# A change to a kernel

A Trainium2 kernel in Tile. Each change is traced through the code before it is run; then its result is given, and at the end why.

## The inputs

From the reference program:

~~~python
kernel_name = 'mk_sandwich_d2_jaxref_r8_917bb6'
~~~

The reference program's inputs, by name, type and shape:

~~~text
L0_attn_x: float32 [2, 1024, 256]
L0_attn_wq_codes: float32 [256, 2048]
L0_attn_wq_scales: float32 [8, 2048]
L0_attn_bq: float32 [2048]
L0_attn_wk_codes: float32 [256, 2048]
L0_attn_wk_scales: float32 [8, 2048]
L0_attn_bk: float32 [2048]
L0_attn_wv_codes: float32 [256, 2048]
L0_attn_wv_scales: float32 [8, 2048]
L0_attn_bv: float32 [2048]
L0_attn_wo_codes: float32 [2048, 256]
L0_attn_wo_scales: float32 [64, 256]
L0_attn_bo: float32 [256]
L0_ffn_gate_w: float32 [704, 256]
L0_ffn_up_w: float32 [704, 256]
L0_ffn_down_w: float32 [256, 704]
L0_ffn_gate_s: float32 [704]
L0_ffn_up_s: float32 [704]
L0_ffn_down_s: float32 [256]
L1_attn_w_attn: float32 [256, 768]
L1_attn_b_attn: float32 [768]
L1_attn_w_proj: float32 [256, 256]
L1_attn_b_proj: float32 [256]
L1_ffn_gate_w: float32 [16, 256]
L1_ffn_Wg: float32 [16, 256, 128]
L1_ffn_Wu: float32 [16, 256, 128]
L1_ffn_Wd: float32 [16, 128, 256]
L1_ffn_sWg: float32 [256, 256]
L1_ffn_sWu: float32 [256, 256]
L1_ffn_sWd: float32 [256, 256]
~~~

## The kernel

This version passes the check below. Parts that the changes do not touch are left out, as marked.

~~~python
import math
from contextlib import ExitStack
import concourse.bass as bass
import concourse.tile as tile
from concourse import mybir
from concourse.masks import make_identity
F32 = mybir.dt.float32
F16 = mybir.dt.float16
BF16 = mybir.dt.bfloat16
I32 = mybir.dt.int32
AF = mybir.ActivationFunctionType
ALU = mybir.AluOpType
AX = mybir.AxisListType
PSUM = bass.MemoryType.PSUM
DRAM = bass.MemoryType.DRAM
P = 128
B, T, D = 2, 1024, 256
NT = T // P
H0, HD0 = 16, 128
INTER = 704
NI = 6
H1, HD1 = 16, 16
E, IM, TOPK = 16, 128, 8
# ... lines 24 to 29 left out
class Net:
# ... lines 31 to 34 left out
    def rstd(self, var, eps, w):
        nc, sp = self.nc, self.small
# ... lines 37 to 43 left out
        t = sp.tile([P, NT], F32, name="rs_t")[:, :n]
        for _ in range(3):
            nc.vector.scalar_tensor_tensor(t, y, -0.5, y, op0=ALU.mult, op1=ALU.mult)
            nc.vector.tensor_mul(t, t, v)
            nc.vector.scalar_tensor_tensor(y, t, 1.5, y, op0=ALU.add, op1=ALU.mult)
        return y
    def stats(self, src, n):
        nc, sp = self.nc, self.small
        mv = sp.tile([P, NT, 2], F32, name="ln_mv")
        for i in range(n):
            st = sp.tile([P, 6], F32, name="ln_st")
            nc.vector.bn_stats(st, src(i))
            nc.vector.bn_aggr(mv[:, i, :], st)
        r = self.rstd(mv[:, :n, 1], EPS, n)
# ... lines 58 to 96 stand in the diff
            nc.vector.tensor_scalar(
# ... lines 98 to 109 stand in the diff
        nc.vector.scalar_tensor_tensor(dst_lo, src, scale, dst_hi, op0=ALU.mult, op1=ALU.subtract)
    def setup(self, ctx):
        nc, tc = self.nc, self.tc
        self.const = ctx.enter_context(tc.tile_pool(name="const", bufs=1))
        self.small = ctx.enter_context(tc.tile_pool(name="small", bufs=4))
        self.work = ctx.enter_context(tc.tile_pool(name="work", bufs=1))
        self.dram = ctx.enter_context(tc.tile_pool(name="dram", bufs=2, space=DRAM))
        self.pss = ctx.enter_context(tc.tile_pool(name="pss", bufs=2, space=PSUM))
        self.psa = ctx.enter_context(tc.tile_pool(name="psa", bufs=2, space=PSUM))
        self.psp = ctx.enter_context(tc.tile_pool(name="psp", bufs=2, space=PSUM))
        c = self.const
        self.ident_f = c.tile([P, P], F32, name="ident32")
# ... lines 122 to 127 stand in the diff
        self.pre = {}
        todo = []
        for name, src, scale in (("wa", self.wa_in, WS1), ("wp", self.wp_in, WS1), ("eg", self.eg_in, WSM),
                                 ("eu", self.eu_in, WSM), ("ed", self.ed_in, WSM)):
            n = src.shape[1]
            d = self.dram.tile([P, 2, n], F16, name="pre_" + name, bufs=1)
# ... lines 134 to 141 stand in the diff
                todo.append(f)
        return todo
    def l0_setup(self):
# ... lines 145 to 147 left out
        self.bv16 = c.tile([P, 2, H0], F16, name="bv16")
# ... lines 149 to 151 left out
        s = self.work.tile([8, 256], F32, name="sel_f", tag="w_s")
# ... lines 153 to 158 left out
        self.wg = {}
    def l0_dequant(self, dst, codes, sc):
        nc = self.nc
        ps = self.psp.tile([P, 512], F32, name="psp")
        for k in range(2):
            nc.tensor.matmul(ps[:, 256 * k : 256 * k + 256], self.sel[:, k * P : (k + 1) * P],
                             sc, start=True, stop=True)
        nc.vector.tensor_mul(dst, codes, ps.rearrange("p (k f) -> p k f", k=2))
# ... lines 167 to 175 stand in the diff
        cs = w.tile([P, 2, 3, 256], F32, name="w_c")
        ss = w.tile([8, 3, 256], F32, name="w_s")
        sb = w.tile([8, 3, 256], BF16, name="w_b")
        nc.sync.dma_start(cs, self.wqkv_c[pair].rearrange("k p n f -> p k n f"))
        nc.sync.dma_start(ss, self.wqkv_s[pair])
        nc.vector.tensor_copy(sb, ss)
        for n, dst in enumerate((g["k"], g["q"], g["v"])):
            self.l0_dequant(dst[:, :, sl], cs[:, :, n, :], sb[:, n, :])
    def l0_wo(self, pair):
        nc, w = self.nc, self.work
# ... lines 186 to 188 left out
        nc.sync.dma_start(cs, self.wo_c[pair * 256 : pair * 256 + 256, :].rearrange("(k p) f -> p k f", p=P))
        nc.sync.dma_start(ss, self.wo_s[pair * 8 : pair * 8 + 8, :])
        nc.vector.tensor_copy(sb, ss)
        n = 2 * (pair % 2)
        self.l0_dequant(self.wg[pair // 2]["o"][:, n : n + 2, :], cs, sb)
    def l0_bias(self):
        nc = self.nc
        ps = self.psp.tile([P, 512], F32, name="psp")
        for h in range(H0):
# ... lines 198 to 209 stand in the diff
        h = st["h"]
        g, hs = self.wg[h // 4], slice((h % 4) * P, (h % 4) * P + P)
        w, bias, dst = ((g["q"], self.bqkv[:, 0, h : h + 1], st["q"]), (g["k"], self.bqkv[:, 1, h : h + 1], st["k"]))[which]
        ps = self.psp.tile([P, 512], F32, name="psp")
# ... lines 214 to 220 stand in the diff
                                       op0=ALU.add, op1=ALU.subtract)
    def l0_v(self, st, t4):
        nc = self.nc
        h = st["h"]
# ... lines 225 to 235 stand in the diff
        sl = slice(4 * t4, 4 * t4 + 4)
        nc.scalar.copy(v[:, 0, sl, :], pv)
        nc.vector.tensor_sub(v[:, 1, sl, :], pv, v[:, 0, sl, :])
    def l0_soft(self, st, qt):
        nc = self.nc
        q, k = st["q"], st["k"]
        ps = self.pss.tile([P, T], F32, name="pss")
        qs = slice(qt * P, (qt + 1) * P)
        order = [(0, 0, 0), (0, 1, 0), (0, 0, 1), (0, 1, 1), (1, 0, 0), (1, 0, 1)]
        for a, bb, c in order:
            sl = slice(c * 512, c * 512 + 512)
            nc.tensor.matmul(ps[:, sl], q[:, a, qs], k[:, bb, sl],
# ... lines 248 to 250 left out
        nc.vector.reduce_max(nm, ps, axis=AX.X)
        nb = self.small.tile([P, 1], F32, name="nb")
        nc.vector.tensor_scalar(nb, nm, -sc, LN64, op0=ALU.mult, op1=ALU.add)
        e = self.new_e()
        ch = st["ch"][qt // 4]
        nc.scalar.activation(e, ps, AF.Exp, bias=nb, scale=sc, accum_out=ch["sum"][:, qt % 4 : qt % 4 + 1])
        hl = self.new_hl().rearrange("p (a k) -> p a k", a=2)
        nc.scalar.copy(hl[:, 0, :], e)
        if qt % 8 in (1, 4, 7):
            nc.vector.tensor_sub(hl[:, 1, :], e, hl[:, 0, :])
        else:
            nc.gpsimd.tensor_sub(hl[:, 1, :], e, hl[:, 0, :])
# ... lines 263 to 269 stand in the diff
            nc.vector.reciprocal(s, s)
            rd = self.dram.tile([4, P], F32, name="rd", bufs=4)
            nc.sync.dma_start(rd.rearrange("t p -> p t"), s)
            nc.sync.dma_start(ch["r"], rd.rearrange("t p -> (t p)").unsqueeze(0).to_broadcast([P, 512]))
    def l0_av(self, st, c, part):
        nc = self.nc
        ch = st["ch"][c // 2]
        if c % 2 == 0 and part == 0:
            ch["ps"] = self.psa.tile([P, 512], F32, name="psa")
        o = (c % 2) * 256
        ps, PT, v = ch["ps"][:, o : o + 256], st["PT"][c], st["v"]
        for kt in range(4 * part, 4 * part + 4):
            for n, (a, bb) in enumerate(((0, 0), (0, 1), (1, 0))):
                nc.tensor.matmul(ps, v[:, a, kt, :], PT[:, 8 * bb + kt, :],
                                 start=(kt == 0 and n == 0), stop=(kt == 7 and n == 2))
        if part == 1 and c % 2 == 1:
            t = self.work.tile([P, 512], F32, name="ot", bufs=1)
            nc.vector.tensor_mul(t, ch["ps"], ch["r"])
            OT = st["OT"]
            h4 = st["h"] % 4
            sl = slice(c // 2 * 512, c // 2 * 512 + 512)
            nc.scalar.copy(OT[:, h4, 0, sl], t)
            nc.gpsimd.tensor_sub(OT[:, h4, 1, sl], t, OT[:, h4, 0, sl])
    def l0_out(self, st, g, t2):
        nc = self.nc
        OT, y = st["OT"], self.l0_y
        ps = self.psp.tile([P, 512], F32, name="psp")
        for i in range(2):
            t = 2 * t2 + i
            for h4 in range(4):
                for j in range(2):
                    nc.tensor.matmul(ps[:, 256 * i : 256 * i + 256], OT[:, h4, j, t * P : (t + 1) * P],
                                     self.wg[g]["o"][:, h4, :],
                                     start=(h4 == 0 and j == 0), stop=(h4 == 3 and j == 1))
        pv = ps.rearrange("p (t f) -> p t f", t=2)
        y = y[t2 // 2]
        t2 = (t2, t2 % 2)
        ys = y[:, 2 * t2[1] : 2 * t2[1] + 2, :]
        if g == 0:
            nc.vector.tensor_scalar(ys, pv, 1.0 / 64, None, op0=ALU.mult)
        else:
            nc.vector.scalar_tensor_tensor(ys, pv, 1.0 / 64, ys, op0=ALU.mult, op1=ALU.add)
# ... lines 312 to 331 stand in the diff
            if h % 4 == 0:
                st["OT"] = self.l0p.tile([P, 4, 2, T], F16, name="OT", bufs=1)
            else:
                st["OT"] = heads[-1]["OT"]
            heads.append(st)
# ... lines 337 to 355 left out
        todo, out_todo = [], []
        for s in range(n + 12):
            if s < n:
                b, h, qt = steps[s]
# ... lines 360 to 367 left out
            if 0 <= a < n:
                b, h, qt = steps[a]
                self.l0_av(heads[a // 8], qt // 2, qt % 2)
                if h % 4 == 3 and qt == 7:
# ... lines 372 to 375 left out
                    out_todo = [lambda g=h // 4, t2=t2, st=heads[a // 8]: self.l0_out(st, g, t2) for t2 in range(4)]
            if s < n:
                if qt_of(s) == 1 and s // 8 + 1 < n // 8:
                    todo = proj_pieces(s // 8 + 1)
                if todo:
                    todo.pop(0)()
            if out_todo and not (h == H0 - 1 and s % 2 and s < n):
                out_todo.pop(0)()
            filler(s)
    def ffn_weights(self):
        nc, c = self.nc, self.ffp
        self.fg = c.tile([P, 2, INTER], BF16, name="fg")
        self.fu = c.tile([P, 2, INTER], BF16, name="fu")
# ... lines 389 to 399 stand in the diff
                nc.sync.dma_start(t[:r, sl], self.fdT[(3 * k + i) * P : (3 * k + i) * P + r, :])
                nc.gpsimd.tensor_copy(self.fd[:r, 3 * k + i, :], t[:r, sl])
        gs = c.tile([P, NI], F32, name="gs")
        us = c.tile([P, NI], F32, name="us")
        for src, dst in ((self.gate_s, gs), (self.up_s, us)):
            nc.sync.dma_start(dst[:, 0:5], src[0 : 5 * P].rearrange("(k p) -> p k", p=P))
            nc.sync.dma_start(dst[0:64, 5:6], src[5 * P : INTER].unsqueeze(1))
        self.gh = c.tile([P, NI], F32, name="gh")
        self.gu = c.tile([P, NI], F32, name="gu")
        for rows, cols in ((P, slice(0, 5)), (64, slice(5, 6))):
            nc.vector.tensor_scalar(self.gh[:rows, cols], gs[:rows, cols], 0.5, None, op0=ALU.mult)
            nc.vector.scalar_tensor_tensor(self.gu[:rows, cols], gs[:rows, cols], 8.0, us[:rows, cols],
                                           op0=ALU.mult, op1=ALU.mult)
        self.ds_bc = c.tile([P, D], F32, name="ds_bc")
        nc.sync.dma_start(self.ds_bc, self.down_s.unsqueeze(0).to_broadcast([P, D]))
        nc.vector.tensor_scalar(self.ds_bc, self.ds_bc, 1.0 / 16, None, op0=ALU.mult)
# ... lines 416 to 437 stand in the diff
            nc.scalar.activation(th, pg, AF.Tanh, scale=self.gh[:rows, i : i + 1])
            nc.vector.scalar_tensor_tensor(th, th, 1.0, pg, op0=ALU.add, op1=ALU.mult)
            nc.vector.scalar_tensor_tensor(th, pu, self.gu[:rows, i : i + 1], th, op0=ALU.mult, op1=ALU.mult)
            h = st["h"]
            nc.scalar.copy(h[:rows, i, 0, :], th)
            nc.gpsimd.tensor_sub(h[:rows, i, 1, :], th, h[:rows, i, 0, :])
        def down(c):
            if c % 2 == 0:
                st["y"] = self.new_y()
            ps = self.psp.tile([P, 512], F32, name="psp")
            for t in range(2):
                for i in range(NI):
                    rows = P if i < 5 else 64
                    for j in range(2):
                        nc.tensor.matmul(ps[:, 256 * t : 256 * t + 256],
                                         st["h"][:rows, i, j, t * P : (t + 1) * P], self.fd[:rows, i, :],
                                         start=(i == 0 and j == 0), stop=(i == NI - 1 and j == 1))
            pv = ps.rearrange("p (t f) -> p t f", t=2)
            t2 = c % 2
# ... lines 457 to 464 stand in the diff
        return todo
    def l1_weights(self):
        nc, p, c = self.nc, self.work, self.const
        self.wa16 = p.tile([P, 2, 2, 3 * D], F16, name="wa16", tag="w_c")
        self.wp16 = p.tile([P, 2, 2, D], F16, name="wp16", tag="w_s")
        for src, dst in ((self.pre["wa"], self.wa16), (self.pre["wp"], self.wp16)):
            nc.sync.dma_start(dst.rearrange("p a k f -> p a (k f)"), src)
        bqk = c.tile([P, 4], F32, name="bqk")
        nc.sync.dma_start(bqk, self.ba[0 : 2 * D].rearrange("(m p) -> p m", p=P))
        nc.vector.tensor_scalar(bqk, bqk, WS1, None, op0=ALU.mult)
        self.bqk = bqk
        bv = c.tile([P, 2], F32, name="l1_bv")
        nc.sync.dma_start(bv, self.ba[2 * D : 3 * D].rearrange("(m p) -> p m", p=P))
        bv16 = c.tile([P, 2, 2], F16, name="l1_bv16")
        self.split_w(bv16[:, 0, :], bv16[:, 1, :], bv, WS1)
        ps = self.psp.tile([P, 512], F32, name="psp")
        n = 0
        for k in range(2):
            for a, w in ((0, 0), (0, 1), (1, 0)):
# ... lines 484 to 497 stand in the diff
        self.mask = c.tile([P, P], BF16, name="mask")
# ... lines 499 to 550 stand in the diff
            pv = ps.rearrange("p (t h d) -> p t h d", t=4, h=8)
# ... lines 552 to 559 stand in the diff
        units = []
        for i in range(NT):
            if i < 4:
# ... lines 563 to 566 left out
        sums, ys, live = {}, {}, {}
        def soft(u):
            i, hs = units[u]
            if hs[0] == 0:
                sums[i] = self.small.tile([P, 8], F32, name="l1_sum", bufs=3)
            nh, w = len(hs), (i + 1) * P
            ps = self.pss.tile([P, T], F32, name="pss")
            pv = ps.rearrange("p (n k) -> p n k", n=nh)[:, :, :w]
            for n, h in enumerate(hs):
# ... lines 576 to 583 stand in the diff
            nm = self.small.tile([P, 2], F32, name="l1_nm")
            nc.vector.reduce_max(nm[:, :nh], pv, axis=AX.X)
            nb = self.small.tile([P, 2], F32, name="l1_nb")
            nc.vector.tensor_scalar(nb[:, :nh], nm[:, :nh], -sc, LN64, op0=ALU.mult, op1=ALU.add)
            e = self.new_e()
            ev = e[:, : nh * w].rearrange("p (n k) -> p n k", n=nh)
            for n, h in enumerate(hs):
                nc.scalar.activation(ev[:, n, :], pv[:, n, :], AF.Exp, bias=nb[:, n : n + 1], scale=sc,
                                     accum_out=sums[i][:, h : h + 1])
            hl = self.new_hl()
            hv = hl[:, : 2 * nh * w].rearrange("p (a x) -> p a x", a=2)
# ... lines 595 to 605 left out
            PT = live["PT"][:, 16 * (u % 2) : 16 * (u % 2) + 16, :]
            nc.sync.dma_start_transpose(out=PT[:, : 2 * nh * (i + 1), :], in_=hl[:, : 2 * nh * w])
            live[u] = PT
        def av(u):
            i, hs = units[u]
            PT = live.pop(u)
# ... lines 612 to 616 left out
            for n, h in enumerate(hs):
                for kt in range(n1):
                    last = h == 7 and kt == i
# ... lines 620 to 625 left out
        def fin(i):
# ... lines 627 to 633 left out
            hl = self.small.tile([P, 2, P], F16, name="l1_yhl", bufs=2)
            nc.scalar.copy(hl[:, 0, :], yf)
            nc.gpsimd.tensor_sub(hl[:, 1, :], yf, hl[:, 0, :])
            if m == 0:
                dst = yT[:, :, i * P : (i + 1) * P]
            else:
                dst = self.small.tile([P, 2, P], F16, name="l1_yT1", bufs=2)
# ... lines 641 to 644 left out
        todo = []
        for u in range(len(units) + LAG):
            def f(u=u):
                if u < len(units):
                    soft(u)
                if u >= LAG:
                    av(u - LAG)
            todo.append(f)
        return todo
    def l1_proj(self, b, i, yT):
# ... lines 655 to 657 left out
        for kt in range(2):
            for a, w in ((0, 0), (0, 1), (1, 0)):
                nc.tensor.matmul(pp[:, :D], yT[kt][:, a, :], self.wp16[:, w, kt, :],
                                 start=(n == 0), stop=(n == 5))
                n += 1
        if i % 4 == 0:
            self.l1_yl = self.new_y()
# ... lines 665 to 671 stand in the diff
        self.eu = c.tile([P, 2, NE, 2, P], F16, name="eu")
        self.rg = c.tile([P, 2, 2, E], F16, name="rg")
        t = p.tile([P, 2, E], F32, name="rg_st", bufs=1)
# ... lines 675 to 677 left out
        nc.sync.dma_start(self.eu.rearrange("p a e k f -> p a (e k f)"), self.pre["eu"])
    def moe(self, b, ne):
# ... lines 680 to 693 stand in the diff
                                         start=(n == 0), stop=(n == 5))
                        n += 1
            sg = p.tile([P, 4, E], F32, name="sg", bufs=1)
            sgf = sg.rearrange("p t e -> p (t e)")
            nc.scalar.activation(sgf, ps[:, : 4 * E], AF.Tanh, scale=0.5 / WSM)
            nc.vector.tensor_scalar(sgf, sgf, 0.5, 0.5, op0=ALU.mult, op1=ALU.add)
            m8 = p.tile([P, 4, TOPK], F32, name="m8", bufs=1)
            rest = p.tile([P, 4, E], F32, name="rest", bufs=1)
            for t in range(4):
                nc.vector.max(out=m8[:, t, :], in_=sg[:, t, :])
                nc.vector.match_replace(out=rest[:, t, :], in_to_replace=m8[:, t, :], in_values=sg[:, t, :],
                                        imm_value=0.0)
            nc.vector.tensor_sub(sg, sg, rest)
            s = p.tile([P, 4], F32, name="s8", bufs=1)
            nc.vector.tensor_reduce(s, m8, axis=AX.X, op=ALU.add)
            nc.vector.tensor_scalar(s, s, 1e-6, None, op0=ALU.add)
            nc.vector.reciprocal(s, s)
            for t in range(4):
                nc.vector.tensor_scalar(sg[:, t, :], sg[:, t, :], s[:, t : t + 1], 2.5,
                                        op0=ALU.mult, op1=ALU.mult)
# ... lines 714 to 720 stand in the diff
            st["d", hf] = d
        def comb(c, g):
            d = st["d", c // 2]
            cb = p.tile([P, 2, 256], F32, name="cb", bufs=3)
            o = (c % 2) * 256
# ... lines 726 to 733 stand in the diff
                ps = self.pss.tile([P, T], F32, name="pss").rearrange("p (n f) -> p n f", n=2)
            for i in range(ne):
                for o, w in ((0, self.eg), (256, self.eu)):
                    n = 0
                    for kt in range(2):
                        for a, x in ((0, 0), (0, 1), (1, 0)):
                            nc.tensor.matmul(ps[:, i, o : o + 256], w[:, a, e0 + i, kt, :], xT[:, 2 * x + kt, sl],
# ... lines 741 to 743 left out
            if ne == 1:
                th = p.tile([P, 1, 256], F32, name="m_t", bufs=3)
                h = p.tile([P, 2, 1, 256], F16, name="m_h", bufs=3)
# ... lines 747 to 751 left out
            nc.vector.scalar_tensor_tensor(th, pu, 1.0 / 16, th, op0=ALU.mult, op1=ALU.mult)
            if e0 < E:
                g = e0 // 2
                nc.gpsimd.tensor_mul(th, th, st["cb", c, g][:, e0 % 2 : e0 % 2 + ne, :])
            nc.scalar.copy(h[:, 0, :, :], th)
# ... lines 757 to 759 left out
        def down(c, e):
            if e == 0:
                st["py", c] = self.psa.tile([P, 512], F32, name="psa")
                for z in range(2):
                    nc.tensor.matmul(st["py", c][:, 256 * z : 256 * z + 256], self.zero[:, :P], self.zero,
# ... lines 765 to 771 stand in the diff
            for t in range(2):
                for a, w in ((0, 0), (0, 1), (1, 0)):
                    nc.tensor.matmul(py[:, 256 * t : 256 * t + 256], h[:, a, t * P : (t + 1) * P],
                                     st["wd"][:, w, e % 2, :], start=False,
                                     stop=(e == NE - 1 and t == 1 and a == 1), skip_group_check=True)
            if e == NE - 1:
                if c % 2 == 0:
                    st["y"] = self.new_y()
                y = st["y"]
                t2 = c % 2
# ... lines 782 to 788 stand in the diff
        for n in range(len(seq) + LAG):
            def f(n=n):
                if n < len(seq):
                    c, e = seq[n]
                    if c % 2 == 0 and e == 0:
                        start(c // 2)
                        comb(c, 0)
                        comb(c, 1)
                    if e < 12 and e % 2 == 0:
                        comb(c, e // 2 + 2)
                    elif e in (12, 14) and c % 2 == 0:
                        comb(c + 1, e // 2 - 6)
                    unit(c, e, ne)
                if n >= LAG:
                    c, e = seq[n - LAG]
                    for i in range(ne):
                        down(c, e + i)
            todo.append(f)
# ... lines 807 to 813 stand in the diff
        nc, tc = self.nc, self.tc
# ... lines 815 to 822 stand in the diff
            def at(s, fs, step=1):
                for n, f in enumerate(fs):
                    side.setdefault(s + n * step, []).append(f)
            last = B * H0 * 8
            qkv, st = {}, {}
            at(30, [self.ffn_weights])
# ... lines 829 to 838 stand in the diff
            def weave(main, sides):
                pos = [0] * len(sides)
                for i, f in enumerate(main):
                    f()
                    for k, (fs, lo, hi) in enumerate(sides):
                        while pos[k] < len(fs) and (i + 1 - lo) * len(fs) >= (pos[k] + 1) * (hi - lo):
                            fs[pos[k]]()
                            pos[k] += 1
                for k, (fs, lo, hi) in enumerate(sides):
                    for f in fs[pos[k] :]:
                        f()
            yT = {}
            def attn(b, m):
                if m == 0:
# ... lines 853 to 871 stand in the diff
            if self.stop != "x4":
                self.dump()
def qt_of(s):
    return s % 8
def _lay_out(a):
    import numpy as np
    d = {"x_in": a["L0_attn_x"]}
    def heads(n, rows):
        w = [np.asarray(a[f"L0_attn_{k}_{n}"]) for k in ("wk", "wq", "wv")]
        return np.stack([x.reshape(rows, H0 // 2, 256) for x in w], 2).transpose(1, 0, 2, 3)
    d["wqkv_c"] = heads("codes", D).reshape(H0 // 2, 2, P, 3, 256)
    d["wqkv_s"] = heads("scales", 8)
    d["wo_c"], d["wo_s"], d["bo"] = a["L0_attn_wo_codes"], a["L0_attn_wo_scales"], a["L0_attn_bo"]
    d["bqkv_in"] = np.stack([np.asarray(a[f"L0_attn_{k}"]).reshape(H0, P) for k in ("bq", "bk", "bv")]).transpose(2, 0, 1)
    for n, k in (("fgT", "gate_w"), ("fuT", "up_w"), ("fdT", "down_w")):
        d[n] = np.asarray(a[f"L0_ffn_{k}"]).T
    for k in ("gate_s", "up_s", "down_s"):
# ... lines 889 to 896 stand in the diff
        s = np.asarray(a[f"L1_ffn_s{k}"]).reshape(D, 2, IM).transpose(1, 0, 2)
        d[n] = np.concatenate([w, s]).reshape(NE, 2, P, IM).transpose(2, 0, 1, 3).reshape(P, -1)
    w = np.concatenate([np.asarray(a["L1_ffn_Wd"]), np.asarray(a["L1_ffn_sWd"]).reshape(2, IM, D)])
    d["ed_in"] = w.transpose(1, 0, 2).reshape(P, -1)
    return {k: np.ascontiguousarray(v) for k, v in d.items()}
def kernel(**inputs):
# ... lines 903 to 906 left out
    for n, a in _lay_out(inputs).items():
        arrays[f"in_{n}"] = a
        args[n] = nc.dram_tensor(f"in_{n}", a.shape, mybir.dt.from_np(a.dtype), kind="ExternalInput").ap()
# ... lines 910 to 914 left out
~~~

## The check

Each version is built for the chip and then run in the instruction-level simulator with its race detector on. The run must end, and the outputs must be finite and agree with the reference within bounds. A version can fail by a data race, a semaphore race, a deadlock, NaN or inf, wrong values, a read of memory that it has not written, or a refusal by the build. The simulator fills memory that was never written with NaN and refuses most reads of bytes that still belong to an earlier tile. Tile gives a tile its slot at its first write; tiles of one tag take their slots in the order in which the code first writes them, while other ready work may be reordered; a deadlock over slots is found when the kernel is built.

## Change 1, to the kernel above

~~~diff
--- before.py
+++ after.py
@@ -58,39 +58,48 @@
         return mv, r
     def rows(self, ap, half):
         return ap[half * 512 : half * 512 + 512, :].rearrange("(t p) d -> p t d", p=P)
-    def ln_T(self, b, half, xT):
+    def ln_T(self, layer, b, half, x):
         nc, sp = self.nc, self.work
-        x = sp.tile([P, 4, D], F32, name="xs", bufs=2)
-        nc.sync.dma_start(x, self.rows(self.x[b, half], 0))
+        xT = self.xT[layer, b, half] = sp.tile([P, 4, 512], F16, name="xT", bufs=4)
         mv, r = self.stats(lambda i: x[:, i, :], 4)
-        for i2 in range(2):
-            xn = sp.tile([P, 2, D], F32, name="ln_xn")
-            hl = sp.tile([P, 2, 2, D], F16, name="ln_hl")
-            for ii in range(2):
-                i = 2 * i2 + ii
-                nc.vector.tensor_scalar(
-                    xn[:, ii, :], x[:, i, :], mv[:, i, 0:1], r[:, i : i + 1],
-                    op0=ALU.subtract, op1=ALU.mult,
-                )
-            nc.scalar.copy(hl[:, :, 0, :], xn)
-            nc.gpsimd.tensor_sub(hl[:, :, 1, :], xn, hl[:, :, 0, :])
-            for ii in range(2):
-                t = 4 * half + 2 * i2 + ii
-                nc.sync.dma_start_transpose(
-                    out=xT[:, :, t * P : (t + 1) * P],
-                    in_=hl[:, ii, :, :].rearrange("p a d -> p (a d)"),
-                )
+        for i in range(4):
+            xn = sp.tile([P, D], F32, name="ln_xn", bufs=2)
+            hl = sp.tile([P, 2, D], F16, name="ln_hl", bufs=2)
+            nc.vector.tensor_scalar(xn, x[:, i, :], mv[:, i, 0:1], r[:, i : i + 1],
+                                    op0=ALU.subtract, op1=ALU.mult)
+            nc.scalar.copy(hl[:, 0, :], xn)
+            if layer == 0 and b == 0:
+                nc.vector.tensor_sub(hl[:, 1, :], xn, hl[:, 0, :])
+            else:
+                nc.gpsimd.tensor_sub(hl[:, 1, :], xn, hl[:, 0, :])
+            nc.sync.dma_start_transpose(out=xT[:, :, i * P : (i + 1) * P], in_=hl.rearrange("p a d -> p (a d)"))
+    def ln_first(self, b):
+        for half in range(2):
+            x = self.new_y()
+            self.nc.sync.dma_start(x, self.rows(self.x[b, half], 0))
+            self.ln_T(0, b, half, x)
     def new_y(self):
         return self.work.tile([P, 4, D], F32, name="y4", bufs=3)
+    def extra(self, pool, **n):
+        self.more = (pool, n)
+        self.turn = {}
+    def _new(self, name, shape, dtype, bufs):
+        pool, n = self.more
+        k = self.turn.get(name, 0)
+        self.turn[name] = k + 1
+        m = n.get(name, 0)
+        if k % (bufs + m) < bufs:
+            return self.work.tile(shape, dtype, name=name, bufs=bufs)
+        return pool.tile(shape, dtype, name=name, tag=name + "_x", bufs=m)
     def new_e(self):
-        return self.work.tile([P, T], F32, name="e", bufs=3)
+        return self._new("e", [P, T], F32, 3)
     def new_hl(self):
-        return self.work.tile([P, 2 * T], F16, name="hl", bufs=3)
+        return self._new("hl", [P, 2 * T], F16, 3)
     def new_PT(self):
-        return self.work.tile([P, 16, 256], F16, name="PT", bufs=3)
-    def ln_add(self, b, half, y, out=None):
+        return self._new("PT", [P, 16, 256], F16, 3)
+    def ln_add(self, layer, b, half, y):
         nc, sp = self.nc, self.work
-        x = sp.tile([P, 4, D], F32, name="xs", bufs=2)
+        x = sp.tile([P, 4, D], F32, name="xr", bufs=1)
         nc.sync.dma_start(x, self.rows(self.x[b, half], 0))
         mv, r = self.stats(lambda i: y[:, i, :], 4)
         for i in range(4):
@@ -98,12 +107,13 @@
                 y[:, i, :], y[:, i, :], mv[:, i, 0:1], r[:, i : i + 1],
                 op0=ALU.subtract, op1=ALU.mult,
             )
-        nc.gpsimd.tensor_add(y, y, x)
-        if out is None:
+            nc.gpsimd.tensor_add(y[:, i, :], y[:, i, :], x[:, i, :])
+        if layer < 3:
             self.x[b, half] = self.dram.tile([4 * P, D], F32, name="x_d", bufs=4)
             nc.sync.dma_start(self.rows(self.x[b, half], 0), y)
+            self.ln_T(layer + 1, b, half, y)
         else:
-            nc.sync.dma_start(self.rows(out[b], half), y)
+            nc.sync.dma_start(self.rows(self.out[b], half), y)
     def split_w(self, dst_hi, dst_lo, src, scale):
         nc = self.nc
         nc.scalar.activation(dst_hi, src, AF.Copy, scale=scale)
@@ -122,6 +132,7 @@
         make_identity(nc, self.ident_f)
         self.zero = c.tile([P, 256], BF16, name="zero")
         nc.gpsimd.memset(self.zero, 0.0)
+        self.xT = {}
         self.x = {(b, h): self.x_in[b, 512 * h : 512 * h + 512, :] for b in range(B) for h in range(2)}
     def presplit(self):
         nc = self.nc
@@ -134,8 +145,8 @@
             self.pre[name] = d
             for c in range(0, n, 512):
                 def f(src=src, d=d, c=c, scale=scale):
-                    t = self.work.tile([P, 512], F32, name="xs_w", tag="xs", bufs=2)
-                    hl = self.work.tile([P, 2, 512], F16, name="hl_w", tag="ln_hl")
+                    t = self.work.tile([P, 512], F32, name="st_w", tag="st")
+                    hl = self.work.tile([P, 2, 512], F16, name="hl_w")
                     nc.sync.dma_start(t, src[:, c : c + 512])
                     self.split_w(hl[:, 0, :], hl[:, 1, :], t, scale)
                     nc.sync.dma_start(d[:, :, c : c + 512], hl)
@@ -167,9 +178,11 @@
     def l0_weights(self, pair):
         nc, w = self.nc, self.work
         if pair % 2 == 0:
-            t = w.tile([P, 8, 512], BF16, name="wg", bufs=4)
-            g = dict(k=t[:, 0:2, :], q=t[:, 2:4, :], v=t[:, 4:6, :],
-                     o=t[:, 6:8, :].rearrange("p a (h f) -> p (a h) f", h=2))
+            pool, kw = (w, dict(tag="wg", bufs=6)) if pair < 6 else (self.l0p, dict(tag="wg_l", bufs=2))
+            t = pool.tile([P, 4, 512], BF16, name="wg_kq", **kw)
+            t2 = pool.tile([P, 4, 512], BF16, name="wg_vo", **kw)
+            g = dict(k=t[:, 0:2, :], q=t[:, 2:4, :], v=t2[:, 0:2, :],
+                     o=t2[:, 2:4, :].rearrange("p a (h f) -> p (a h) f", h=2))
             self.wg[pair // 2] = g
         g = self.wg[pair // 2]
         sl = slice((pair % 2) * 256, (pair % 2) * 256 + 256)
@@ -198,12 +211,11 @@
             for j in range(2):
                 nc.tensor.matmul(ps[0:1, 0:D], self.bv16[:, j, h : h + 1], self.wg[h // 4]["o"][:, h % 4, :],
                                  start=(h == 0 and j == 0), stop=(h == H0 - 1 and j == 1))
-        row = self.work.tile([1, D], F32, name="bo_row", tag="xs", bufs=2)
-        bo = self.work.tile([1, D], F32, name="bo_in_t", tag="xs", bufs=2)
+        bo = self.work.tile([1, D], F32, name="bo_in_t", tag="st")
         nc.sync.dma_start(bo, self.bo.unsqueeze(0))
-        nc.vector.tensor_add(row, bo, ps[0:1, 0:D])
+        nc.vector.tensor_add(bo, bo, ps[0:1, 0:D])
         d = self.dram.tile([1, D], F32, name="bo_d", bufs=1)
-        nc.sync.dma_start(d, row)
+        nc.sync.dma_start(d, bo)
         nc.sync.dma_start(self.bo_bc, d.to_broadcast([P, D]))
     def l0_qk(self, st, which, c):
         nc = self.nc
@@ -214,7 +226,7 @@
         sl = slice(c * 512, c * 512 + 512)
         for kt in range(2):
             for j in range(2):
-                nc.tensor.matmul(ps, w[:, kt, hs], st["xT"][:, 2 * j + kt, sl],
+                nc.tensor.matmul(ps, w[:, kt, hs], self.xT[0, st["b"], c][:, 2 * j + kt, :],
                                  start=(kt == 0 and j == 0), stop=(kt == 1 and j == 1))
         nc.scalar.activation(dst[:, 0, sl], ps, AF.Identity, bias=bias)
         nc.vector.scalar_tensor_tensor(dst[:, 1, sl], ps, bias, dst[:, 0, sl],
@@ -225,11 +237,10 @@
         v = st["v"]
         ps = self.psp.tile([P, 512], F32, name="psp")
         for i in range(4):
-            t = 4 * t4 + i
             for kt in range(2):
                 for j in range(2):
                     nc.tensor.matmul(ps[:, P * i : P * i + P],
-                                     st["xT"][:, 2 * j + kt, t * P : (t + 1) * P],
+                                     self.xT[0, st["b"], t4][:, 2 * j + kt, i * P : (i + 1) * P],
                                      self.wg[h // 4]["v"][:, kt, (h % 4) * P : (h % 4) * P + P],
                                      start=(kt == 0 and j == 0), stop=(kt == 1 and j == 1))
         pv = ps.rearrange("p (t f) -> p t f", t=4)
@@ -263,7 +274,7 @@
         qq = (qt % 2) * P
         if qt % 2 == 0:
             st["PT"].append(self.new_PT())
-        nc.sync.dma_start_transpose(out=st["PT"][qt // 2][:, :, qq : qq + P], in_=hl.rearrange("p a k -> p (a k)"))
+        self.mark = nc.sync.dma_start_transpose(out=st["PT"][qt // 2][:, :, qq : qq + P], in_=hl.rearrange("p a k -> p (a k)"))
         if qt % 4 == 3:
             s = self.small.tile([P, 4], F32, name="s64")
             nc.vector.tensor_scalar(s, ch["sum"], 1.0 / 64, None, op0=ALU.mult)
@@ -312,20 +323,15 @@
         if g == 3:
             nc.gpsimd.tensor_add(ys, ys, self.bo_bc.unsqueeze(1).to_broadcast([P, 2, D]))
         if g == 3 and t2[1] == 1:
-            self.ln_add(st["b"], t2[0] // 2, y)
+            self.ln_add(0, st["b"], t2[0] // 2, y)
     def l0_attn(self, filler):
         heads = []
         steps = [(b, h, qt) for b in range(B) for h in range(H0) for qt in range(8)]
         n = len(steps)
-        xTs = {}
-        def xT(b):
-            if b not in xTs:
-                xTs[b] = self.work.tile([P, 4, T], F16, name="xT", bufs=2)
-                for hf in range(2):
-                    self.ln_T(b, hf, xTs[b])
-            return xTs[b]
         def new_head(b, h):
-            st = dict(b=b, h=h, xT=xT(b), ch=[], PT=[])
+            if h == 0:
+                self.ln_first(b)
+            st = dict(b=b, h=h, ch=[], PT=[])
             st["q"] = self.l0p.tile([P, 2, T], F16, name="q", bufs=2)
             st["k"] = self.l0p.tile([P, 2, T], F16, name="k", bufs=2)
             st["v"] = self.work.tile([P, 2, 8, P], F16, name="v", bufs=2)
@@ -389,11 +395,11 @@
         self.fd = c.tile([P, NI, D], BF16, name="fd")
         for src, dst in ((self.fgT, self.fg), (self.fuT, self.fu)):
             for k in range(2):
-                t = self.work.tile([P, INTER], F32, name="ff_st", tag="xs", bufs=2)
+                t = self.work.tile([P, INTER], F32, name="ff_st", tag="st")
                 nc.sync.dma_start(t, src[k * P : (k + 1) * P, :])
                 nc.gpsimd.tensor_copy(dst[:, k, :], t)
         for k in range(2):
-            t = self.work.tile([P, 3 * D], F32, name="ff_st", tag="xs", bufs=2)
+            t = self.work.tile([P, 3 * D], F32, name="ff_st", tag="st")
             for i in range(3):
                 r = P if 3 * k + i < 5 else 64
                 sl = slice(i * D, i * D + D)
@@ -416,22 +422,18 @@
     def ffn(self, b):
         nc = self.nc
         st = {}
-        def start():
-            st["xT"] = self.work.tile([P, 4, T], F16, name="xT", bufs=2)
-            self.ln_T(b, 0, st["xT"])
-        def start2():
-            self.ln_T(b, 1, st["xT"])
         def gu(c, i):
             if i == 0:
                 st["h"] = self.ffw.tile([P, NI, 2, 256], F16, name="ff_h")
             rows = P if i < 5 else 64
-            sl = slice(c * 256, c * 256 + 256)
+            sl = slice((c % 2) * 256, (c % 2) * 256 + 256)
+            xT = self.xT[1, b, c // 2]
             isl = slice(i * P, i * P + rows)
             ps = self.psp.tile([P, 512], F32, name="psp")
             for o, w in ((0, self.fg), (256, self.fu)):
                 for kt in range(2):
                     for j in range(2):
-                        nc.tensor.matmul(ps[:rows, o : o + 256], w[:, kt, isl], st["xT"][:, 2 * j + kt, sl],
+                        nc.tensor.matmul(ps[:rows, o : o + 256], w[:, kt, isl], xT[:, 2 * j + kt, sl],
                                          start=(kt == 0 and j == 0), stop=(kt == 1 and j == 1))
             pg, pu = ps[:rows, 0:256], ps[:rows, 256:512]
             th = self.ffw.tile([P, 256], F32, name="ff_t", bufs=2)[:rows]
@@ -457,8 +459,8 @@
             nc.vector.tensor_mul(st["y"][:, 2 * t2 : 2 * t2 + 2, :], pv,
                                  self.ds_bc.unsqueeze(1).to_broadcast([P, 2, D]))
             if t2 == 1:
-                self.ln_add(b, c // 2, st["y"])
-        todo = [start, start2]
+                self.ln_add(1, b, c // 2, st["y"])
+        todo = []
         for c in range(4):
             todo += [lambda c=c, i=i: gu(c, i) for i in range(NI)]
             todo += [lambda c=c: down(c)]
@@ -484,14 +486,14 @@
                 nc.tensor.matmul(ps[0:1, 0:D], bv16[:, a, k : k + 1], self.wp16[:, w, k, :],
                                  start=(n == 0), stop=(n == 5))
                 n += 1
-        row = self.work.tile([1, D], F32, name="bp_row", tag="xs", bufs=2)
+        row = self.work.tile([1, D], F32, name="bp_row", tag="st")
         nc.sync.dma_start(row, self.bp.unsqueeze(0))
         nc.vector.scalar_tensor_tensor(row, ps[0:1, 0:D], 1.0 / (WS1 * WS1), row, op0=ALU.mult, op1=ALU.add)
         d = self.dram.tile([1, D], F32, name="bp_d", bufs=1)
         nc.sync.dma_start(d, row)
         self.bp_bc = c.tile([P, D], F32, name="bp_bc")
         nc.sync.dma_start(self.bp_bc, d.to_broadcast([P, D]))
-        m = self.work.tile([P, P], F32, name="mask_f", tag="xs", bufs=2)
+        m = self.work.tile([P, P], F32, name="mask_f", tag="st")
         nc.gpsimd.memset(m, 0.0)
         nc.gpsimd.affine_select(out=m, in_=m, pattern=[[-1, P]], compare_op=ALU.is_ge, fill=NEG,
                                 base=0, channel_multiplier=1)
@@ -499,52 +501,42 @@
         nc.vector.tensor_copy(self.mask, m)
         self.ident = c.tile([P, P], BF16, name="ident")
         nc.vector.tensor_copy(self.ident, self.ident_f)
-    def l1_start(self, b, hf):
-        if hf == 0:
-            self.l1_xT = self.work.tile([P, 4, T], F16, name="xT", bufs=2)
-        self.ln_T(b, hf, self.l1_xT)
     def l1_qkv(self, b, m):
         nc, p = self.nc, self.work
         st = {}
         def qk(which, c):
+            n = "qk"[which]
             if c == 0:
-                st["sq"] = p.tile([P, 2, T], F16, name="l1_sq", tag="e", bufs=3)
-                n = "qs" if which == 0 else "ks"
-                st[n] = p.tile([P, 4, T], F16, name=n, tag="wg", bufs=4)
-                st["d"] = self.dram.tile([3, P, T], F16, name="l1_d", bufs=2)
-            xT, sq, d = self.l1_xT, st["sq"], st["d"]
+                st["d" + n] = self.dram.tile([2, 2, 3, 64, 512], F16, name="l1_d", bufs=4)
+            sq = p.tile([P, 2, 512], F16, name="l1_sq", tag="hl_w", bufs=1)
+            st[n, c] = p.tile([P, 4, 512], F16, name="l1_" + n, tag="wg", bufs=6)
+            d = st["d" + n][c]
             ps = self.psp.tile([P, 512], F32, name="psp")
             col = which * D + m * P
-            sl = slice(c * 512, c * 512 + 512)
-            n = 0
+            k = 0
             for kt in range(2):
                 for w, x in ((0, 0), (0, 1), (1, 0)):
-                    nc.tensor.matmul(ps, self.wa16[:, w, kt, col : col + P], xT[:, 2 * x + kt, sl],
-                                     start=(n == 0), stop=(n == 5))
-                    n += 1
+                    nc.tensor.matmul(ps, self.wa16[:, w, kt, col : col + P], self.xT[2, b, c][:, 2 * x + kt, :],
+                                     start=(k == 0), stop=(k == 5))
+                    k += 1
             bias = self.bqk[:, 2 * which + m : 2 * which + m + 1]
-            nc.scalar.activation(sq[:, 0, sl], ps, AF.Identity, bias=bias)
-            nc.vector.scalar_tensor_tensor(sq[:, 1, sl], ps, bias, sq[:, 0, sl], op0=ALU.add, op1=ALU.subtract)
-            if c == 1:
-                parts = (0, 1, 0) if which == 0 else (0, 0, 1)
-                dst = st["qs"] if which == 0 else st["ks"]
-                for i, a in enumerate(parts):
-                    nc.sync.dma_start(d[i], sq[:, a, :])
-                for g in range(2):
-                    for i in range(3):
-                        r0 = 64 * g + 16 * i
-                        nc.sync.dma_start(dst[r0 : r0 + 16, :, :],
-                                          d[i, 64 * g : 64 * g + 64, :].rearrange("(j r) t -> r j t", r=16))
+            nc.scalar.activation(sq[:, 0, :], ps, AF.Identity, bias=bias)
+            nc.vector.scalar_tensor_tensor(sq[:, 1, :], ps, bias, sq[:, 0, :], op0=ALU.add, op1=ALU.subtract)
+            for i, a in enumerate((0, 1, 0) if which == 0 else (0, 0, 1)):
+                nc.sync.dma_start(d[:, i, :, :], sq[:, a, :])
+            for g in range(2):
+                nc.sync.dma_start(
+                    st[n, c][64 * g : 64 * g + 48, :, :],
+                    d[g].rearrange("i (r j) t -> (i r) j t", j=4))
         def vv(t4):
             if t4 == 0:
                 st["v"] = p.tile([P, 8, 8, 32], F16, name="v1", tag="v", bufs=2)
             ps = self.psp.tile([P, 512], F32, name="psp")
             for i in range(4):
-                t = 4 * t4 + i
                 n = 0
                 for kt in range(2):
                     for x, w in ((0, 0), (0, 1), (1, 0)):
-                        nc.tensor.matmul(ps[:, P * i : P * i + P], self.l1_xT[:, 2 * x + kt, t * P : (t + 1) * P],
+                        nc.tensor.matmul(ps[:, P * i : P * i + P], self.xT[2, b, t4][:, 2 * x + kt, i * P : (i + 1) * P],
                                          self.wa16[:, w, kt, 2 * D + m * P : 2 * D + m * P + P],
                                          start=(n == 0), stop=(n == 5))
                         n += 1
@@ -552,8 +544,10 @@
             v = st["v"][:, 4 * t4 : 4 * t4 + 4, :, :]
             nc.scalar.copy(v[:, :, :, 0:16], pv)
             nc.vector.tensor_sub(v[:, :, :, 16:32], pv, v[:, :, :, 0:16])
-        todo = [lambda which=which, c=c: qk(which, c) for which in range(2) for c in range(2)]
-        todo += [lambda t4=t4: vv(t4) for t4 in range(2)]
+        todo = []
+        for c in range(2):
+            todo += [lambda which=which, c=c: qk(which, c) for which in (1, 0)]
+            todo.append(lambda c=c: vv(c))
         return todo, st
     def l1_attn(self, b, m, st, yT):
         nc, p = self.nc, self.work
@@ -576,8 +570,8 @@
                 r0, j = 64 * (h // 4), h % 4
                 for k0 in range(0, w, 512):
                     k1 = min(k0 + 512, w)
-                    nc.tensor.matmul(pv[:, n, k0:k1], st["qs"][r0 : r0 + 48, j, i * P : (i + 1) * P],
-                                     st["ks"][r0 : r0 + 48, j, k0:k1], start=True, stop=(k1 != w),
+                    nc.tensor.matmul(pv[:, n, k0:k1], st["q", i // 4][r0 : r0 + 48, j, (i % 4) * P : (i % 4 + 1) * P],
+                                     st["k", k0 // 512][r0 : r0 + 48, j, 0 : k1 - k0], start=True, stop=(k1 != w),
                                      skip_group_check=True)
                 nc.tensor.matmul(pv[:, n, w - P : w], self.ident, self.mask, start=False, stop=True,
                                  skip_group_check=True)
@@ -665,7 +659,7 @@
         nc.vector.scalar_tensor_tensor(self.l1_yl[:, i % 4, :], pp[:, :D], 1.0 / (WS1 * WS1), self.bp_bc,
                                        op0=ALU.mult, op1=ALU.add)
         if i % 4 == 3:
-            self.ln_add(b, i // 4, self.l1_yl)
+            self.ln_add(2, b, i // 4, self.l1_yl)
     def moe_weights(self):
         nc, c, p = self.nc, self.moec, self.moep
         self.eg = c.tile([P, 2, NE, 2, P], F16, name="eg")
@@ -680,14 +674,11 @@
         nc, p = self.nc, self.moep
         st = {}
         def start(hf):
-            if hf == 0:
-                st["xT"] = self.work.tile([P, 4, T], F16, name="xT", bufs=2)
-            xT = st["xT"]
-            self.ln_T(b, hf, xT)
+            xT = self.xT[3, b, hf]
             ps = self.psp.tile([P, 512], F32, name="psp")
             for t in range(4):
                 n = 0
-                tok = slice((4 * hf + t) * P, (4 * hf + t + 1) * P)
+                tok = slice(t * P, (t + 1) * P)
                 for kt in range(2):
                     for x, w in ((0, 0), (0, 1), (1, 0)):
                         nc.tensor.matmul(ps[:, E * t : E * t + E], xT[:, 2 * x + kt, tok], self.rg[:, w, kt, :],
@@ -714,7 +705,7 @@
             pt = self.psp.tile([P, 512], F32, name="psp")
             for t in range(4):
                 nc.tensor.transpose(pt[:E, t * P : (t + 1) * P], sg[:, t, :], self.ident_f)
-            cT = self.work.tile([E, 512], F32, name="cT", tag="xs", bufs=2)
+            cT = self.work.tile([E, 512], F32, name="cT", tag="st")
             nc.vector.tensor_copy(cT, pt[:E, :])
             d = self.dram.tile([E, 512], F32, name="cT_d", bufs=2)
             nc.sync.dma_start(d, cT)
@@ -726,8 +717,8 @@
             nc.sync.dma_start(cb, d[2 * g : 2 * g + 2, o : o + 256].unsqueeze(0).to_broadcast([P, 2, 256]))
             st["cb", c, g] = cb
         def unit(c, e0, ne):
-            xT = st["xT"]
-            sl = slice(c * 256, c * 256 + 256)
+            xT = self.xT[3, b, c // 2]
+            sl = slice((c % 2) * 256, (c % 2) * 256 + 256)
             if ne == 1:
                 ps = self.psp.tile([P, 512], F32, name="psp").rearrange("p (n f) -> p n f", n=1)
             else:
@@ -765,7 +756,7 @@
                                      start=(z == 0), stop=False, skip_group_check=True)
             py = st["py", c]
             if e % 2 == 0:
-                st["wd"] = p.tile([P, 2, 2, D], F16, name="wd", bufs=3)
+                st["wd"] = p.tile([P, 2, 2, D], F16, name="wd", bufs=2)
                 nc.sync.dma_start(st["wd"].rearrange("p a e f -> p a (e f)"),
                                   self.pre["ed"][:, :, e * D : (e + 2) * D])
             h = st.pop(("h", c, e))
@@ -782,7 +773,7 @@
                 nc.vector.tensor_scalar(y[:, 2 * t2 : 2 * t2 + 2, :], py.rearrange("p (t f) -> p t f", t=2),
                                         1.0 / (512 * WSM), None, op0=ALU.mult)
                 if t2 == 1:
-                    self.ln_add(b, c // 2, y, out=self.out)
+                    self.ln_add(3, b, c // 2, y)
         seq = [(c, e) for c in range(4) for e in range(0, NE, ne)]
         LAG = 2
         todo = []
@@ -807,7 +798,7 @@
         return todo
     def dump(self):
         for (b, h), ap in self.x.items():
-            t = self.work.tile([P, 4, D], F32, name="xs", bufs=2)
+            t = self.new_y()
             self.nc.sync.dma_start(t, self.rows(ap, 0))
             self.nc.sync.dma_start(self.rows(self.out[b], h), t)
     def run(self):
@@ -815,8 +806,10 @@
         with ExitStack() as ctx:
             self.setup(ctx)
             right = ctx.enter_context(ExitStack())
-            self.l0p = right.enter_context(tc.tile_pool(name="l0p", bufs=2, side="right"))
             self.ffp = right.enter_context(tc.tile_pool(name="ffp", bufs=1, side="right"))
+            l0 = right.enter_context(ExitStack())
+            self.l0p = l0.enter_context(tc.tile_pool(name="l0p", bufs=2, side="right"))
+            self.extra(None)
             self.ffw = self.ffp
             self.l0_setup()
             side = {}
@@ -829,10 +822,15 @@
             at(34, self.presplit(), 2)
             at(last // 2 + 18, self.ffn(0), 2)
             at(last - 60, [self.l1_weights])
-            at(last - 40, [lambda: self.l1_start(0, 0), lambda: self.l1_start(0, 1)], 4)
             qkv[0, 0], st[0, 0] = self.l1_qkv(0, 0)
             at(last - 12, qkv[0, 0], 2)
-            self.l0_attn(lambda s: [f() for f in side.pop(s, [])])
+            def filler(s):
+                fs = side.pop(s, [])
+                if fs:
+                    with tc.issue_after(self.mark.ins if hasattr(self.mark, "ins") else self.mark):
+                        for f in fs:
+                            f()
+            self.l0_attn(filler)
             for s in sorted(side):
                 for f in side[s]:
                     f()
@@ -853,19 +851,23 @@
                     yT[b] = self.work.tile([P, 2, T], F16, name="l1_yT", bufs=1)
                 return self.l1_attn(b, m, st[b, m], yT[b])
             def free_right():
+                self.extra(None)
                 right.close()
                 self.moec = ctx.enter_context(tc.tile_pool(name="moec", bufs=1, side="right"))
                 self.moep = ctx.enter_context(tc.tile_pool(name="moep", bufs=2, side="right"))
                 self.moe_weights()
+                self.extra(self.moep, hl=1)
+            l0.close()
+            l1x = right.enter_context(tc.tile_pool(name="l1x", bufs=1, side="right"))
+            self.extra(l1x, e=2, hl=3, PT=2)
             qkv[0, 1], st[0, 1] = self.l1_qkv(0, 1)
-            weave(attn(0, 0), [(self.ffn(1), 0, 44), (qkv[0, 1], 30, 48)])
+            weave(attn(0, 0), [(self.ffn(1), 0, 44), (qkv[0, 1], 24, 40)])
             free_right()
             qkv[1, 0], st[1, 0] = self.l1_qkv(1, 0)
             qkv[1, 1], st[1, 1] = self.l1_qkv(1, 1)
             moe0 = self.moe(0, 1)
-            weave(attn(0, 1), [([lambda: self.l1_start(1, 0), lambda: self.l1_start(1, 1)], 0, 10),
-                               (qkv[1, 0], 30, 48), (moe0[:8], 34, 50)])
-            weave(attn(1, 0), [(moe0[8:40], 0, 50), (qkv[1, 1], 30, 48)])
+            weave(attn(0, 1), [(qkv[1, 0], 24, 40), (moe0[:8], 34, 50)])
+            weave(attn(1, 0), [(moe0[8:40], 0, 50), (qkv[1, 1], 24, 40)])
             weave(attn(1, 1), [(moe0[40:], 0, 50)])
             for f in self.moe(1, 2):
                 f()
@@ -889,8 +891,10 @@
         d[k] = a[f"L0_ffn_{k}"]
     def split(w):
         return np.asarray(w).reshape(2, P, -1).transpose(1, 0, 2).reshape(P, -1)
-    d["wa_in"], d["wp_in"] = split(a["L1_attn_w_attn"]), split(a["L1_attn_w_proj"])
-    d["ba"], d["bp"] = a["L1_attn_b_attn"], a["L1_attn_b_proj"]
+    order = np.arange(D).reshape(4, 4, HD1).transpose(0, 2, 1).reshape(-1)
+    order = np.concatenate([order, D + order, np.arange(2 * D, 3 * D)])
+    d["wa_in"], d["wp_in"] = split(np.asarray(a["L1_attn_w_attn"])[:, order]), split(a["L1_attn_w_proj"])
+    d["ba"], d["bp"] = np.asarray(a["L1_attn_b_attn"])[order], a["L1_attn_b_proj"]
     d["rgT"] = np.asarray(a["L1_ffn_gate_w"]).T
     for n, k in (("eg_in", "Wg"), ("eu_in", "Wu")):
         w = np.asarray(a[f"L1_ffn_{k}"])
~~~

### Trace

1. Hunks in order.
- `ln_T` takes a resident `x`, writes `self.xT[layer,b,half]` [P,4,512] F16, tag xT, bufs=4. `ln_xn`/`ln_hl` get bufs=2.
- `ln_first` loads through `new_y` (y4, 3 slots). `_new`/`extra` rotate e, hl, PT over two pools. `ln_add` uses `xr`, adds per chunk, then calls `ln_T`.
- Staging moves to tags `st` and `hl_w`, one slot each by the work pool default.
- Layer 0 weights: two 4096 B tiles per group, tag wg bufs=6, last group in l0p `wg_l`.
- `bo` is added in place; q, k, v readers index xT per half; `self.mark` is recorded.
- The ffn, l1 and moe starts vanish. l1 q/k are split per half, with a [2,2,3,64,512] DRAM tile.
- wd goes to 2 slots; `cT` uses `st`; `dump` uses y4.
- `run`: l0p is nested above ffp, `issue_after` wraps the fillers, l1x is added, weave ranges move. `_lay_out` permutes q/k columns.

2. xT slots: can four hold everything? [0,0,0] and [0,0,1] come first. `new_head(1,0)` at about step 121 adds [0,1,0] and [0,1,1]. The last outputs of batch 0, after step 128, write [1,0,0] and [1,0,1], after head 15 of batch 0 has been projected. ffn(0) runs at 146..200. `down(1)`, near step 172, writes [2,0,0] after `gu(1,5)` last read [1,0,0]; `down(3)` likewise replaces [1,0,1]. At the end of layer 0, [1,1,*] replace [0,1,*]. ffn(1) then turns [1,1,*] into [2,1,*]. [3,0,*] are born in attn(0,1), after `qkv[0,1]` finished reading [2,0,*]. [3,1,*] come in attn(1,1), after `qkv[1,1]`. Four are live at most; every replaced tile's readers are earlier in the code.

3. Does each dictionary read find its entry? `qkv[0,0]` at 244..254 needs [2,0,*], traced by 200. ffn(1) needs [1,1,*], produced in the tail of `l0_attn`. `moe0[:8]` runs from 34 in attn(0,1) and needs [3,0,0] from `l1_proj` at i=3. The unit lines are left out, but e has room for two heads while i<4, so about 16 units plus LAG precede it. `start(1)` is item 36 of moe0, in the next weave. No KeyError.

4. y4: `ln_first(1)` runs while both batch 0 `l0_y` tiles are probably live (their creation is left out). One slot remains; the second load waits until `ln_T(0,1,0)` has read the first, and that work needs a free xT slot and slots of `ln_xn`, `ln_hl` and the `small` tags, but no further y4 slot. Later come one `l1_yl` and one moe tile. No cycle arises.

5. wg tag: groups 0..2 fill six slots. The four tiles of `qkv[0,0]` start at 244, after group 0 and 1 work; group 2's outputs are issued near 232. `qkv[0,1]` is harder: k0 and q0 take two free slots. k1 takes that of q0 from (0,0), whose last reader is i=3. q1 is traced at i+1=38, while k0, k1, q1 of (0,0) are live and k0, q0, k1 of (0,1) fill the rest. Is that a deadlock? The blocked instruction is the final DMA into q1. The sooner of k0, k1 or q1 (0,0) frees it after its remaining score matmuls. Those need psum, e, hl and PT slots, none of which waits for q1. Other ready work may pass the DMA, and `sq` was released by the DRAM writes before it. The next wg tile is for `qkv[1,0]`, in the following weave. It costs overlap only.

6. q/k layout. Permuted row 64G+4r+j holds old column 64G+16j+r. `d[g].rearrange("i (r j) t -> (i r) j t", j=4)` gives row 16i+r, head j. The strides merge: 16 steps of 4*512 equal one i step of 64*512. The shape is [48,4,512], equal to the destination slice. The read `r0 : r0 + 48` covers just the written rows. Bias `ba` is permuted alike, and v columns keep their order. `parts` stay hi,lo,hi and hi,hi,lo.

7. The store `d[:, i, :, :]` is [2,64,512] against `sq[:, a, :]` [128,512]. Order agrees: partition 64g+r goes to (g,r). Is the unequal rank accepted? Element counts match, and the partition side walks dim 0 only, as the Trainium skill's SBUF page requires. The skill does not say whether the builder demands equal shapes; this stays a risk.

8. Score slices: k0 is 0 or 512, so `st["k", k0 // 512]` with `0 : k1 - k0` is right; q uses i//4 and i%4. Banks and start flags are unchanged.

9. `ln_add`: chunk i is normalised, then added on GpSimd, all SBUF. `ln_T` statistics read y afterwards and only read it, as does the store to x_d, so no hazard between them. For x_d, the old tile is read into `xr` before the new one is written, and the new data depends on that read.

10. `st` and `hl_w`: each user is consumed before the next first write; `row` is finished by its DRAM store and `m` by `tensor_copy`. `tensor_add(bo, bo, ps[0:1, 0:D])` has a single PSUM input, which is legal. In `ln_T`, chunk 2a+kt matches readers `2 * j + kt`.

11. `issue_after(self.mark)`: the first filler with work is s=30, after a transpose exists. Edges go from an earlier sync DMA to later filler DMAs. That transpose may wait for a PT slot freed by `l0_av`, which precedes the filler in the code and reads nothing it makes. No cycle.

12. Pools: on the right, ffp then l0p; `l0.close()` removes the top, then l1x opens. `right.close()` follows the weave that finished ffn(1) and attn(0,0), with `extra(None)` before it. With m=0, `k % 3 < 3` always chooses work.

13. Bytes per partition in layer 0: xs -8192, wg -8192, xr +4096, st +3072, hl_w +2048, wg_l +8192; xT, ln_xn and ln_hl are unchanged: +1024. l1x is 8192+12288+16384=36864, below the printed l0p share of 40960. MoE: -7168-2048+4096, lower. The full total cannot be formed; growth is small.

14. Weighing: slots, names and permutation all close. The riskiest new access is the q1 write in a full wg tag, closed by `st["q", i // 4]` and its readers not depending on q1. The store shape and the +1024 bytes leave a residue for a build refusal. The forecast is a pass.

Verdict before the run: it passes the check (chance of passing: 72 in 100).

### Result

The version passed the check.

## Why change 1 passed

A near version deadlocked:

~~~text
DeadlockException: Deadlock detected!
Tile xr_6868 (needed by I-6869, InstDMACopy from kernel.py::103) is waiting for a slot of tag 'xr' (without tag= or offset=, a tile's tag is its name) of pool 'work' (bufs=1); all of that tag's slots are held by xr_6647.
Tile bo_row_6507 (needed by I-6510, InstTensorTensor from kernel.py::217) is waiting for a slot of tag 'st' of pool 'work' (bufs=1); all of that tag's slots are held by bo_in_t_6508.
Tile pss_7759 (needed by I-7760, InstMatmult from kernel.py::259) is waiting for a slot of tag 'pss' (without tag= or offset=, a tile's tag is its name) of pool 'pss' (bufs=2); all of that tag's slots are held by pss_7673, pss_7719.
[cut]
~~~

From that version to this one (the hunks that bear on the fault; 3 others are left out):

~~~diff
--- before.py
+++ after.py
@@ -212,10 +212,9 @@
                 nc.tensor.matmul(ps[0:1, 0:D], self.bv16[:, j, h : h + 1], self.wg[h // 4]["o"][:, h % 4, :],
                                  start=(h == 0 and j == 0), stop=(h == H0 - 1 and j == 1))
-        row = self.work.tile([1, D], F32, name="bo_row", tag="st")
         bo = self.work.tile([1, D], F32, name="bo_in_t", tag="st")
         nc.sync.dma_start(bo, self.bo.unsqueeze(0))
-        nc.vector.tensor_add(row, bo, ps[0:1, 0:D])
+        nc.vector.tensor_add(bo, bo, ps[0:1, 0:D])
         d = self.dram.tile([1, D], F32, name="bo_d", bufs=1)
-        nc.sync.dma_start(d, row)
+        nc.sync.dma_start(d, bo)
         nc.sync.dma_start(self.bo_bc, d.to_broadcast([P, D]))
     def l0_qk(self, st, which, c):
~~~

The most fragile place is `l0_bias` on tag `st`, which has one slot in pool `work`. Here `bo` is the only tile: the DMA writes it, `nc.vector.tensor_add(bo, bo, ps[0:1, 0:D])` updates it in place, and `nc.sync.dma_start(d, bo)` stores it. No second tile is needed while `bo` lives.

The near version had two tiles on that tag. Slots go out at first write, so `bo_in_t` took the slot at its load, although `row` was declared first. The add then had to read `bo_in_t` and write `row`, so the slot could be freed only after an instruction that itself needed it. The message names this pair: `bo_row_6507`, needed by `I-6510` (InstTensorTensor), waits while `bo_in_t_6508` holds every slot. The rule comes from the stated slot behaviour and the message.

The `xr` and `pss` waits are likely followers; the cut message does not link them. The kernel before the change kept both tiles, but under `tag="xs", bufs=2`, and the second slot protected them. The 3 other differing hunks are not printed, so what they change cannot be checked here, and no version with this hunk alone is shown. The deadlock left no program for a chip.

The trace in hindsight. The forecast was right. Step 10 decided it: "each user is consumed before the next first write", with `bo` now the only `st` tile in `l0_bias`. It checked the add for its PSUM operand but never worked out that a separate output tile would close a cycle on the one slot.

Step 5 says "The blocked instruction is the final DMA into q1". Two DMAs write that tile, and the slot is taken at the first, `g` = 0. The no-deadlock conclusion stands. Step 1 says "The ffn, l1 and moe starts vanish", but `start(hf)` of `moe` stays and loses only its xT tile and its `ln_T` call; step 3 itself counts `start(1)`.

The byte sums recount correctly: +1024, 36864 and 40960. Steps 2, 3 and 4 lean partly on left-out lines for head start, units and `l0_y`. The pass settles the doubts on the unequal-rank store of step 7, the full `wg` tag and the space total, for the build and simulator.

To carry over. When tiles move to a tag with one slot, look for any instruction that reads one tile of the tag and makes the first write of another: the reader holds the slot that the output needs. Count by order of first writes, not by order of `tile()` calls.
